# A change to a kernel

A Trainium2 kernel in raw Bass. Each change is traced through the code before it is run; then its result is given, and at the end why.

## The inputs

From the reference program:

~~~python
kernel_name = 'mk_decoder_postln_d4_seqx_r8_f91a09'
~~~

The reference program's inputs, by name, type and shape:

~~~text
x: float32 [16, 128, 256]
ctx_2048: float32 [16, 128, 256]
mask_BxS2_bk0: bool [16, 128]
L0_attn_Wq: float32 [256, 256]
L0_attn_Wk: float32 [256, 256]
L0_attn_Wv: float32 [256, 256]
L0_attn_Wo: float32 [256, 256]
L0_ffn_router_w: float32 [256, 16]
L0_ffn_router_b: float32 [16]
L0_ffn_expert_w: float32 [256, 256]
L0_ffn_expert_b: float32 [256]
L1_attn_w_qkvz: float32 [6144, 256]
L1_attn_w_ba: float32 [32, 256]
L1_attn_conv_w: float32 [4096, 4]
L1_attn_dt_bias: float32 [16]
L1_attn_A_log: float32 [16]
L1_attn_norm_weight: float32 [128]
L1_attn_w_out: float32 [256, 2048]
L1_xattn_time_decay: float32 [256]
L1_xattn_time_first: float32 [256]
L1_ffn_gate_w: float32 [16, 256]
L1_ffn_w_gate: float32 [16, 256, 176]
L1_ffn_w_up: float32 [16, 256, 176]
L1_ffn_w_down: float32 [16, 176, 256]
L1_ffn_sw_gate: float32 [256, 352]
L1_ffn_sw_up: float32 [256, 352]
L1_ffn_sw_down: float32 [352, 256]
L2_attn_wq: float32 [2048, 256]
L2_attn_wk: float32 [512, 256]
L2_attn_wv: float32 [512, 256]
L2_attn_wo: float32 [256, 2048]
L2_xattn_W_qkv: float32 [768, 256]
L2_xattn_W_o: float32 [256, 256]
L2_xattn_beta_q: float32 []
L2_xattn_beta_k: float32 []
L2_xattn_gate: float32 []
L2_xattn_log_tau: float32 []
L2_ffn_w_gate_up: float32 [1408, 256]
L2_ffn_w_down: float32 [256, 704]
L3_attn_w_qkv: float32 [256, 768]
L3_attn_b_qkv: float32 [768]
L3_attn_w_out: float32 [256, 256]
L3_attn_b_out: float32 [256]
L3_xattn_Wh: float32 [2, 128, 128]
L3_xattn_wg_w: float32 [256, 256]
L3_xattn_wo_w: float32 [256, 256]
L3_xattn_gn_gamma: float32 [256]
L3_xattn_gn_beta: float32 [256]
L3_ffn_w1: float32 [1024, 256]
L3_ffn_w2: float32 [256, 1024]
~~~

## The kernel

This version passes the check below. Parts that the changes do not touch are left out, as marked.

~~~python
from contextlib import ExitStack
import math
import numpy as np
import concourse.bass as bass
from concourse import mybir
F32 = mybir.dt.float32
BF16 = mybir.dt.bfloat16
U32 = mybir.dt.uint32
I32 = mybir.dt.int32
U8 = mybir.dt.uint8
ALU = mybir.AluOpType
ACT = mybir.ActivationFunctionType
AX = mybir.AxisListType
B, S, D = 16, 128, 256
DC = D // 128
TOK = B * S
GROUP = 4
NEG = -1.0e30
class Shared:
    def __init__(self, nc, ctx, dram):
        self.nc, self.dram = nc, dram
        self.turn_next = True
        def sb(name, shape, dt=F32):
            return ctx.enter_context(nc.sbuf_tensor(name, shape, dt))
        self.x = sb("x_tok", [128, B, D])
        self.xT = sb("x_chan", [128, DC, TOK])
        self.mem = sb("ctx_tok", [128, B, D])
        self.memT = sb("ctx_chan", [128, DC, TOK])
        self.ident = sb("ident", [128, 128])
        self.identb = sb("identb", [128, 128], BF16)
        self.ones = sb("ones", [128, 128])
        self.ahead = {}
        self.stats = sb("ln_stats_buf", [128, B, 6])
# ... lines 34 to 39 stand in the diff
        self.across_keys = nc.dram_tensor("l2x_keys_ahead", (128, DC * TOK), F32, kind="Internal").ap()
        self.across_vals = nc.dram_tensor("l2x_vals_ahead", (128, B * D), F32, kind="Internal").ap()
        self.ps = ctx.enter_context(nc.psum_tensor("banks", [128, 8, 512], F32))
def hold(ctx, g, sublayer):
    def part(t, at, *shape):
        flat = t[:, at:at + math.prod(shape)]
        if len(shape) == 1:
            return flat
        if len(shape) == 2:
            return flat.rearrange("p (a b) -> p a b", a=shape[0])
        return flat.rearrange("p (a b c) -> p a b c", a=shape[0], b=shape[1])
    if sublayer is layer1_wkv:
        first = ctx.enter_context(g.nc.sbuf_tensor("weights_ahead", [128, 2048], F32))
        g.ahead.update({
            "l1f_gw": part(first, 0, DC, 32), "l1f_consts": part(first, 64, 538), "l1f_swgu": part(first, 602, DC, 2, SHARED),
            "l2x_knobs": part(first, 512, 4)})
    if sublayer is layer1_moe:
        second = ctx.enter_context(g.nc.sbuf_tensor("more_weights_ahead", [128, 6144], F32))
        g.ahead.update({
            "l2a_wk": part(second, 0, DC, KV, 128), "l2a_wv": part(second, 1024, DC, KV * 128), "l2a_wq": part(second, 2048, DC, 16, 128),
            "l3a_w": part(second, 0, DC, 3 * D), "l3a_shifts": part(second, 1536, 4), "head_parity": part(second, 1540, 2),
            "l3x_gates": part(second, 0, B, D), "l3x_slopes0": part(second, 4096, GROUP, D), "l3x_slopes1": part(second, 5120, GROUP, D)})
class Layer:
    def __init__(self, nc, name):
        self.nc, self.name, self.ctx = nc, name, ExitStack()
        self.sems = []
    def __enter__(self):
# ... lines 67 to 72 left out
    def sb(self, name, shape, dt=F32):
        return self.ctx.enter_context(self.nc.sbuf_tensor(f"{self.name}_{name}", shape, dt))
# ... lines 75 to 77 left out
    def sem_set(self, names):
        return {n: self.sem(n) for n in names.split()}
# ... lines 80 to 126 left out
    V = g.nc.vector
# ... lines 128 to 151 left out
def per_tile(L, name, shape, dt=F32):
# ... lines 153 to 157 left out
def narrow_attention(nc, g, name, rotary):
# ... lines 159 to 161 left out
    with Layer(nc, name) as L:
# ... lines 163 to 184 left out
        s = L.sem_set("loaded w_loaded wo_loaded xT0_loaded xT1_loaded xT2_loaded xT3_loaded x_loaded ctx_loaded zeroed ones_made mask_made biased qk_proj v_proj qk_out v_out rope_products roped packed qT_out kT_out "
                      "scores filled maxed shifted exped probs_turned probs_out pv wide_out back inverted normed "
# ... lines 187 to 195 left out
        def _(sp):
            d = g.dram
# ... lines 198 to 202 left out
            if rotary:
                sp.dma_start(g.ident[:], d["ident"]).then_inc(s["loaded"], 16)
                sp.dma_start(ropes[:], d["ropes"]).then_inc(s["loaded"], 16)
            else:
                sp.dma_start(bias[:], d["l3a_bias"].broadcast_to([128, 4 * D])).then_inc(s["loaded"], 16)
                sp.dma_start(fill[:], d["causal_fill"]).then_inc(s["loaded"], 16)
            sp.dma_start(maskf[:], d["causal"]).then_inc(s["loaded"], 16)
# ... lines 210 to 219 left out
        def _(pool):
            nc.gpsimd.memset(rot[:], 0.0).then_inc(s["zeroed"], 1)
# ... lines 222 to 224 left out
            else:
                pool.wait_ge(s["loaded"], 48)
                nc.gpsimd.tensor_tensor(g.x[:], g.x[:], bc(bias[:, 3 * D:], 1, B), ALU.add).then_inc(s["biased"], 1)
        @block.scalar
        def _(act):
# ... lines 230 to 246 left out
            def exps(i, h):
                act.wait_ge(s["shifted"], 2 * i + h + 1)
                A(heads(probs, h), heads(shifted, h), ACT.Exp, scale=HD ** -0.5).then_inc(s["exped"], 1)
# ... lines 250 to 288 left out
        def _(v):
# ... lines 290 to 339 left out
            v.wait_ge(s["loaded"], 48)
# ... lines 341 to 343 left out
            v.wait_ge(s["zeroed"], 1)
# ... lines 345 to 367 left out
        def _(pe):
# ... lines 369 to 402 left out
            def turn_probs(i, h):
                pe.wait_ge(s["exped"], 2 * i + h + 1)
# ... lines 405 to 438 left out
            for i in range(3):
                project_qk(i)
                project_v(i)
                if i == 0:
                    pe.wait_ge(s["loaded"], 48)
# ... lines 444 to 474 left out
def layer0_cross(nc, g):
    QUADS = B // GROUP
    EARLY = 12
    with Layer(nc, "l0x") as L:
# ... lines 479 to 486 left out
        s = L.sem_set("next_loaded loaded capped any_made scores masked maxed lowered exped summed inverted probs_turned probs_out read added "
# ... lines 488 to 495 left out
        def _(sp):
            m = g.dram["mask"].rearrange("(a b) k -> a (b k)", a=1)
            sp.dma_start(valid8[:].rearrange("p b k -> p (b k)"), m.broadcast_to([128, B * 128])).then_inc(s["loaded"], 16)
            sp.dma_start(g.ahead["l0f_rw"][:], g.dram["l0f_rw"].rearrange("(c p) n -> p c n", p=128)).then_inc(s["next_loaded"], 16)
            sp.dma_start(g.ahead["l0f_rb"][:], g.dram["L0_ffn_router_b"].broadcast_to([128, ROUTED])).then_inc(s["next_loaded"], 16)
            sp.dma_start(g.ahead["l0f_ew"][:], g.dram["L0_ffn_expert_w"].rearrange("(c p) n -> p c n", p=128)).then_inc(s["next_loaded"], 16)
            sp.dma_start(g.ahead["l0f_eb"][:], g.dram["L0_ffn_expert_b"].broadcast_to([128, D])).then_inc(s["next_loaded"], 16)
            sp.wait_ge(s["next_loaded"], 64)
        @block.tensor
        def _(pe):
# ... lines 506 to 511 left out
            def turn_probs(q):
                pe.wait_ge(s["exped"], q + 1)
# ... lines 514 to 536 left out
        def _(v):
# ... lines 538 to 545 left out
            def inverted(q):
                v.wait_ge(s["exped"], q + 1)
# ... lines 548 to 559 left out
            v.wait_ge(s["loaded"], 16)
# ... lines 561 to 580 left out
        def _(act):
            A = nc.scalar.activation
            def exps(q):
                act.wait_ge(s["lowered"], q + 1)
                for i in range(q * GROUP, (q + 1) * GROUP):
                    ins = A(probs[:, i, :], sc[:, i, :], ACT.Exp, bias=rowmax[:, i:i + 1], scale=D ** -0.5, accum_out=rsum[:, i:i + 1])
                ins.then_inc(s["exped"], 1)
# ... lines 588 to 590 left out
            A(g.scratch[:], g.ones[:, 0:1], ACT.Exp)
# ... lines 592 to 606 left out
def layer0_ffn(nc, g):
    SEGS = 8
    LONG = TOK // SEGS
    with Layer(nc, "l0f") as L:
# ... lines 611 to 624 left out
        least = L.sb("least", [128, 1])
        above = L.sb("above", [128, LONG])
        equal = L.sb("equal", [128, LONG])
        place = L.sb("place", [128, LONG])
        counts = L.sb("counts", [128, 2])
        limit = L.sb("limit", [128, 1])
        gate = L.sb("gate", [128, LONG])
        wt = L.sb("wt", [128, 2 * SEGS])
        y = L.sb("y", [128, B, D])
        s = L.sem_set("consts_loaded next_loaded zeroed logits logits_out logits_turned chain exped score_turned score_out "
                      "best_made best_turned wide_made lists_made odd_out counted counts_summed gated weights wt_out expert expert_out biased "
                      "added ln_stats ln_mean ln_var ln_sqrt ln_inverted ln_lowered ln_applied ln_out x_turned x_turned_out")
        ps = g.ps
        shift = L.sb("shift", [128, B])
        EARLY = B // 2
        EXPERT_BANKS = (0, 1, 4, 5)
        lists = ps[:, 4:6, :].rearrange("p a (s k) -> p (a s) k", k=CHOSEN)
        block = L.block()
        def pair(n):
            return ps[:, EXPERT_BANKS[n % 4], :]
        @block.sync
        def _(sp):
            for t, name in ((same, "expert_same"), (ahead, "expert_ahead"), (pick, "segment_pick")):
                sp.dma_start(t[:], g.dram[name]).then_inc(s["consts_loaded"], 16)
            d = g.dram
            sp.dma_start(g.ahead["l1a_wp"][:].rearrange("p c n -> p (c n)"), d["l1a_wp"][0]).then_inc(s["next_loaded"], 16)
            sp.dma_start(g.ahead["l1a_wba"][:], d["l1a_wba"].rearrange("(c p) n -> p c n", p=128)).then_inc(s["next_loaded"], 16)
# ... lines 652 to 658 stand in the diff
            for n in range(B // 2):
                pool.wait_ge(s["expert_out"], n + 1)
                now = y[:, 2 * n:2 * n + 2, :]
                nc.gpsimd.tensor_tensor(now, now, bc(eb[:], 1, 2), ALU.add).then_inc(s["biased"], 1)
        @block.tensor
        def _(pe):
            def experts(n):
                if n >= 4:
                    pe.wait_ge(s["expert_out"], n - 3)
                for i in (2 * n, 2 * n + 1):
                    for c in range(DC):
                        mm = nc.tensor.matmul(pair(n)[:, i % 2 * D:(i % 2 + 1) * D], g.xT[:, c, i * 128:(i + 1) * 128],
                                              ew[:, c, :], start=c == 0, stop=c == 1)
                mm.then_inc(s["expert"], 1)
            for c in range(DC):
                for j in range(4):
                    mm = nc.tensor.matmul(ps[32 * j:32 * j + 32, 2, :], rw[:, c, :], g.xT[:, c, j * 512:(j + 1) * 512], start=c == 0, stop=c == 1)
            mm.then_inc(s["logits"], 1)
            experts(0)
            pe.wait_ge(s["logits_out"], 1)
            for t in range(4):
                mm = nc.tensor.transpose(ps[:, 3, t * 128:(t + 1) * 128], lgT[:, t * 128:(t + 1) * 128], g.ident[:])
            mm.then_inc(s["logits_turned"], 1)
            experts(1)
            experts(2)
            pe.wait_ge(s["chain"], 6)
# ... lines 685 to 708 left out
        def _(v):
            V = nc.vector
            count = [0]
            def link(ins):
                count[0] += 1
                ins.then_inc(s["chain"], 1)
                v.wait_ge(s["chain"], count[0])
# ... lines 716 to 724 left out
            v.wait_ge(s["exped"], 1)
# ... lines 726 to 756 left out
            V.tensor_scalar(above[:], score[:], least[:, 0:1], None, ALU.is_gt).then_inc(s["chain"], 1)
            V.tensor_scalar(equal[:], score[:], least[:, 0:1], None, ALU.is_equal).then_inc(s["chain"], 1)
            count[0] += 2
            v.wait_ge(s["chain"], count[0])
            V.tensor_reduce(counts[:, 0:1], above[:], AX.X, ALU.add).then_inc(s["counted"], 1)
            V.tensor_reduce(counts[:, 1:2], equal[:], AX.X, ALU.add).then_inc(s["counted"], 1)
            v.wait_ge(s["zeroed"], 1)
# ... lines 764 to 786 left out
        def _(act):
# ... lines 788 to 793 left out
            act.wait_ge(s["chain"], 3)
            nc.scalar.activation(lg[:], lg[:], ACT.Exp).then_inc(s["exped"], 1)
# ... lines 796 to 819 left out
def layer1_delta(nc, g):
    with Layer(nc, "l1a") as L:
# ... lines 822 to 851 left out
        s = L.sem_set(
            "rest_loaded wp_loaded wz_loaded wo_loaded wo_scaled zeroed const ba ba_out ba_turned gexp gln gate_chain gates_made "
            "proj tap conv_chain conv_done silu squared sums norm_ln norm_rs norm_out norm_in kq_normed "
# ... lines 855 to 890 left out
        def _(sp):
            d = g.dram
# ... lines 893 to 915 left out
            sp.wait_ge(s["zeroed"], 3)
# ... lines 917 to 962 left out
        def _(pool):
# ... lines 964 to 971 left out
            P.memset(y[:, 0:PITCH:BLK + 1], 1.0).then_inc(s["zeroed"], 1)
            P.memset(x0[:], 0.0).then_inc(s["zeroed"], 1)
            P.memset(xT0[:], 0.0).then_inc(s["zeroed"], 1)
# ... lines 975 to 985 left out
        def _(pe):
# ... lines 987 to 1071 left out
            def round_(i):
# ... lines 1073 to 1118 left out
                def next_sums():
                    if not more:
                        return
                    pe.wait_ge(s["squared"], i + 2)
# ... lines 1123 to 1172 left out
            pe.wait_ge(s["squared"], 1)
# ... lines 1174 to 1193 left out
        def _(act):
# ... lines 1195 to 1207 left out
            def squares(i):
# ... lines 1209 to 1211 left out
                A(sq[:], conv[:, 0:2, :], ACT.Square).then_inc(s["squared"], 1)
            def decay_exp(i, h):
                act.wait_ge(s["scanned"], 2 * i + h + 1)
                A(heads(e, h), heads(e, h), ACT.Exp).then_inc(s["decay_exp"], 1)
# ... lines 1216 to 1220 left out
            def norm_rs(i):
                act.wait_ge(s["norm_ln"], i + 1)
                A(lengths[:], lengths[:], ACT.Exp, scale=-0.5).then_inc(s["norm_rs"], 1)
# ... lines 1224 to 1226 left out
            def gate_norm(i):
# ... lines 1228 to 1230 left out
                A(rs[:], rs[:], ACT.Exp, scale=-0.5).then_inc(s["g_rs"], 1)
# ... lines 1232 to 1293 left out
            A(gt[0], gt[0], ACT.Exp, scale=-1.0).then_inc(s["gexp"], 1)
            A(gt[1], gt[1], ACT.Exp, scale=-1.0).then_inc(s["gexp"], 1)
            A(gates[:, 1, :], gates[:, 1, :], ACT.Exp).then_inc(s["gexp"], 1)
            tap(0, 1)
            act.wait_ge(s["gate_chain"], 6)
            A(gt[0], gt[0], ACT.Ln).then_inc(s["gln"], 1)
            for u in range(2, 4):
                tap(0, u)
            for u in range(2):
                silu(0, u)
            squares(0)
            norm_ln(0)
            norm_rs(0)
            act.wait_ge(s["gates_turned"], 1)
            A(turned, ps[:, 5, 0:256].rearrange("p (a n) -> p a n", a=2), ACT.Copy).then_inc(s["gates_out"], 1)
            for h in range(2):
                decay_exp(0, h)
            for i in range(ROUNDS):
                round_(i)
            act.wait_ge(s["ln_mean"], NB + 1)
            A(g.rstd[:, 0:NB], g.rstd[:, 0:NB], ACT.Sqrt).then_inc(s["ln_sqrt"], 1)
            for h in range(2):
                square(ROUNDS - 1, h)
            for h in range(2):
                now = slice(HALF * h, HALF * h + HALF)
                act.wait_ge(s["gsum"], 2 * ROUNDS - 1 + h)
                A(rs[:, now], ss[:, now], ACT.Sqrt, scale=1.0 / 128, bias=eps[:, 0:1]).then_inc(s["g_rs"], 1)
            for h in range(2):
                output_turned(ROUNDS - 1, h)
# ... lines 1323 to 1328 stand in the diff
            V = nc.vector
            count = [0]
            def link(ins):
                count[0] += 1
                ins.then_inc(s["gate_chain"], 1)
                v.wait_ge(s["gate_chain"], count[0])
            def convolve(i, first, step):
                for u in range(first, first + 2):
                    if step == 0:
                        v.wait_ge(s["tap"], 4 * i + u + 1)
                    else:
                        v.wait_ge(s["conv_chain"], 8 * i + 2 * first + 2 * (step - 1) + u % 2 + 1)
                    j = CONV - 2 - step
                    c = column(i, u)
                    t = conv[:, u, :].rearrange("p (b n) -> p b n", n=S)
                    V.scalar_tensor_tensor(t, raw[:, u, :, j:j + S], cw[:, c, j:j + 1], t, ALU.mult,
                                           ALU.add).then_inc(s["conv_done" if step == 2 else "conv_chain"], 1)
            v.wait_ge(s["const"], 2)
            v.wait_ge(s["ba_turned"], 1)
            ba = ps[:, 5, :].rearrange("p (b j n) -> p j b n", b=4, j=4)
            four = [t.rearrange("p (j b) n -> p j b n", j=4) for t in gt]
            link(V.tensor_copy(four[0], ba[:, :, :, 0:VH]))
            dt = bc(bc(gates[:, 0, :], 1, 4), 1, 4)
            link(V.tensor_tensor(four[2], ba[:, :, :, VH:2 * VH], dt, ALU.add))
            V.scalar_tensor_tensor(gt[1], gt[2], -1.0, gt[2], ALU.mult, ALU.max).then_inc(s["gate_chain"], 1)
            count[0] += 1
            v.wait_ge(s["gexp"], 3)
# ... lines 1356 to 1517 left out
            v.wait_ge(s["zeroed"], 3)
# ... lines 1519 to 1533 left out
                    V.bn_aggr(g.moments[:, t, :], g.stats[:, t, :]).then_inc(s["ln_mean"], 1)
                v.wait_ge(s["ln_mean"], done + NB)
                V.tensor_scalar(g.rstd[:, now], g.moments[:, now, 1], 1e-5, None, ALU.add).then_inc(s["ln_mean"], 1)
                v.wait_ge(s["ln_sqrt"], half + 1)
                V.reciprocal(g.rstd[:, now], g.rstd[:, now]).then_inc(s["ln_mean"], 1)
                if apply_now:
                    apply(half)
            def apply(half):
                v.wait_ge(s["ln_mean"], (NB + 2) * half + NB + 2)
                for t in range(NB * half, NB * half + NB):
                    V.tensor_scalar(g.x[:, t, :], g.x[:, t, :], g.moments[:, t, 0:1], g.rstd[:, t:t + 1],
                                    ALU.subtract, ALU.mult).then_inc(s["ln_out"], 1)
            layer_norm(0, False)
            for h in range(2):
                gate(last, h)
            for h in range(2):
                sum_gated(last, h)
            for h in range(2):
                now = rs[:, HALF * h:HALF * h + HALF]
                v.wait_ge(s["g_rs"], ROUNDS + h)
                V.reciprocal(now, now).then_inc(s["g_inverted"], 1)
                v.wait_ge(s["g_inverted"], h + 1)
                V.tensor_tensor(heads(go, h), heads(go, h), bc(now, 2, 128), ALU.mult).then_inc(s["normed"], 1)
            apply(0)
            for h in range(2):
                add(last, h)
            layer_norm(1, True)
# ... lines 1561 to 1568 stand in the diff
        fv = L.sb("fv", [128, TOK])
        less = L.sb("less", [128, DC])
        zero = L.sb("zero", [128, D])
        wh = L.sb("wh", [128, RH, 128])
# ... lines 1573 to 1579 stand in the diff
        START = -1.0e38
        QUADS = B // GROUP
        EARLY = B // 2
        shift = L.sb("shift", [128, B])
        HALF_TOK = TOK // 2
        AHEAD = 4 * QUADS
# ... lines 1586 to 1592 stand in the diff
        def piece(t, h):
# ... lines 1594 to 1601 stand in the diff
            sp.dma_start(whT[:].rearrange("p h n -> p (h n)"), g.dram["l3x_whT"]).then_inc(s["wh_loaded"], 16)
            sp.dma_start(g.mem[:].rearrange("p b d -> p (b d)"), g.dram["l1f_wd0"]).then_inc(s["wd_loaded"], 16)
            sp.wait_ge(s["zeroed"], 1)
            for n in range(2):
                sp.dma_start(g.moe_sums[n].rearrange("(t p) n -> p t n", p=128), bc(zero[:], 1, B + 1)).then_inc(s["sums_cleared"], 16)
            sp.dma_start(g.ahead["l1f_gw"][:].rearrange("p c n -> p (c n)"), g.dram["l1f_gw"]).then_inc(s["next_loaded"], 16)
            sp.dma_start(g.ahead["l1f_consts"][:], g.dram["l1f_consts"]).then_inc(s["next_loaded"], 16)
            sp.dma_start(g.ahead["l1f_swgu"][:].rearrange("p c h n -> p (c h n)"), g.dram["l1f_swgu"]).then_inc(s["next_loaded"], 16)
            for n in range(SENT):
                into = (g.across_keys, g.across_vals, g.vals_ahead, g.keys_ahead)[n // (RH * QUADS)]
                k = n % (RH * QUADS)
                sp.wait_ge(s["parcelled"], n + 1)
                sp.dma_start(into[:, k * 512:(k + 1) * 512], parcel[:, n % PARCELS, :]).then_inc(s[f"sent{n % PARCELS}"], 16)
            sp.wait_ge(s["sums_cleared"], 32)
            sp.wait_ge(s["wd_loaded"], 16)
            sp.wait_ge(s["next_loaded"], 48)
            for n in range(PARCELS):
                sp.wait_ge(s[f"sent{n}"], 16 * (SENT // PARCELS))
        @block.gpsimd
        def _(pool):
            nc.gpsimd.memset(zero[:], 0.0).then_inc(s["zeroed"], 1)
        @block.tensor
        def _(pe):
            pe.wait_ge(s["wh_loaded"], 32)
            for h in range(RH):
                mm = nc.tensor.matmul(ps[:, 2, h * 128:(h + 1) * 128], whT[:, h, :], whT[:, h, :], start=True, stop=True)
            mm.then_inc(s["squared"], 1)
            def parcels(first, stop):
                for n in range(first, stop):
                    h, q = n // QUADS % RH, n % QUADS
                    bank = ps[:, ahead_bank(n), :]
                    if n >= PARCELS:
                        pe.wait_ge(s["parcelled"], n - PARCELS + 1)
                    if n < AHEAD // 2:
                        for c in range(DC):
                            mm = nc.tensor.matmul(bank, wqx[:, c, h * 128:(h + 1) * 128], g.memT[:, c, q * 512:(q + 1) * 512], start=c == 0, stop=c == 1)
                    elif n < AHEAD:
                        for j in range(2):
                            t = 2 * (n - AHEAD // 2) + j
                            for c in range(DC):
                                mm = nc.tensor.matmul(bank[:, j * D:(j + 1) * D], g.memT[:, c, t * 128:(t + 1) * 128], wox[:, c, :], start=c == 0, stop=c == 1)
                    elif n < AHEAD + RH * QUADS:
                        for j in range(GROUP):
                            t = q * GROUP + j
                            mm = nc.tensor.matmul(bank[:, j * 128:(j + 1) * 128], g.memT[:, h, t * 128:(t + 1) * 128], wh[:, h, :], start=True, stop=True)
                    else:
                        pe.wait_ge(s["square_out"], 1)
                        mm = nc.tensor.matmul(bank, square[:, h, :], g.memT[:, h, q * 512:(q + 1) * 512], start=True, stop=True)
                    mm.then_inc(s["made"], 1)
            def turn_y(first, stop):
                for n in range(first, stop):
                    if n < QUADS:
                        pe.wait_ge(s["y_made"], 1)
                    else:
                        pe.wait_ge(s["y_made"], 2 + n % QUADS // 2)
                        pe.wait_ge(s["added"], n - QUADS + 1)
                    for j in range(GROUP):
                        t = n % QUADS * GROUP + j
                        mm = nc.tensor.transpose(ps[:, 2 + n % QUADS, j * 128:(j + 1) * 128],
# ... lines 1661 to 1669 stand in the diff
        @block.scalar
        def _(act):
            A = nc.scalar.activation
            def slopes(c):
                act.wait_ge(s["slopes_made"], 1)
                if c:
                    act.wait_ge(s["top_made"], c)
                A(decay[:], g.xT[:, c, :], ACT.Identity, scale=0.0, bias=td[:, c:c + 1]).then_inc(s["slopes"], 1)
            def parcels(first, stop):
                for n in range(first, stop):
                    act.wait_ge(s["made"], n + 1)
# ... lines 1681 to 1688 stand in the diff
            parcels(0, SLOTS[0])
            for c in range(DC):
                act.wait_ge(s["fresh_arg"], c + 1)
                A(fresh[:], fresh[:], ACT.Exp).then_inc(s["fresh_made"], 1)
                act.wait_ge(s["keep_arg"], c + 1)
                A(keep[:], keep[:], ACT.Exp, scale=-1.0).then_inc(s["keep_made"], 1)
                if c == 0:
                    slopes(1)
                    act.wait_ge(s["knots_made"], 1)
                A(new[:, c], gap[:], ACT.Relu, bias=less[:, c:c + 1], scale=-1.0).then_inc(s["new_arg"], 1)
                A(old[:, c], gap[:], ACT.Relu, bias=tf[:, c:c + 1]).then_inc(s["old_arg"], 1)
                act.wait_ge(s["new_arg"], c + 1)
                A(new[:, c], new[:, c], ACT.Exp, scale=-1.0).then_inc(s["new_made"], 1)
                act.wait_ge(s["old_arg"], c + 1)
                A(old[:, c], old[:, c], ACT.Exp, scale=-1.0).then_inc(s["old_made"], 1)
                if c == 0:
                    parcels(SLOTS[0], SLOTS[1])
                if c:
                    parcels(SLOTS[2], SLOTS[3])
                    A(g.scratch[:], g.ones[:, 0:1], ACT.Ln)
                for h in range(2):
                    act.wait_ge(s["den_made"], 2 * c + h + 1)
                    A(piece(den, h), piece(den, h), ACT.Ln).then_inc(s["den_ln"], 1)
                for h in range(2):
                    act.wait_ge(s["den_ln"], 2 * c + h + 1)
                    A(piece(den, h), piece(den, h), ACT.Exp, scale=-1.0).then_inc(s["den_inverted"], 1)
                if c == 0:
                    parcels(SLOTS[1], SLOTS[2])
                else:
                    parcels(SLOTS[3], SLOTS[4])
# ... lines 1719 to 1724 left out
        def _(v):
            V = nc.vector
            count = [0]
            def link(ins):
                count[0] += 1
                ins.then_inc(s["chain"], 1)
                v.wait_ge(s["chain"], count[0])
            starts = slice(0, TOK, S)
            now = slice(1, TOK + 1)
            def find_gap(c):
                k = g.xT[:, c, :]
                v.wait_ge(s["slopes"], c + 1)
                link(V.memset(decay[:, starts], START))
                V.tensor_tensor_scan(top[:, now], decay[:], k, 0.0, ALU.add, ALU.max).then_inc(s["top_made"], 1)
                v.wait_ge(s["top_made"], c + 1)
                link(V.tensor_tensor(gap[:], k, top[:, 0:TOK], ALU.subtract))
                link(V.memset(gap[:, starts], -START))
            def weights_of_state(c):
                w = td[:, c:c + 1]
                V.tensor_scalar(fresh[:], gap[:], w, 0.0, ALU.subtract, ALU.min).then_inc(s["fresh_arg"], 1)
                V.tensor_scalar(keep[:], gap[:], w, 0.0, ALU.subtract, ALU.max).then_inc(s["keep_arg"], 1)
            def scans(c):
                v.wait_ge(s["fresh_made"], c + 1)
                V.tensor_tensor(fv[:], fresh[:], g.memT[:, c, :], ALU.mult).then_inc(s["fv_made"], 1)
                v.wait_ge(s["keep_made"], c + 1)
                V.tensor_tensor_scan(bb[:, now], keep[:], fresh[:], 0.0, ALU.mult, ALU.add).then_inc(s["b_scanned"], 1)
                v.wait_ge(s["fv_made"], c + 1)
                V.tensor_tensor_scan(aa[:, now], keep[:], fv[:], 0.0, ALU.mult, ALU.add).then_inc(s["a_scanned"], 1)
                v.wait_ge(s["b_scanned"], c + 1)
                v.wait_ge(s["a_scanned"], c + 1)
            def add_quad(n):
                c, t = n // QUADS, n % QUADS * GROUP
# ... lines 1757 to 1765 stand in the diff
            find_gap(0)
            weights_of_state(0)
            scans(0)
            v.wait_ge(s["old_made"], 1)
            link(V.tensor_tensor(den[:], old[:, 0], bb[:, 0:TOK], ALU.mult))
            V.tensor_tensor(den[:], den[:], new[:, 0], ALU.add).then_inc(s["den_made"], 2)
            V.tensor_tensor(qv[:], new[:, 0], g.memT[:, 0, :], ALU.mult).then_inc(s["qv_made"], 1)
            link(V.tensor_tensor(num[:], old[:, 0], aa[:, 0:TOK], ALU.mult))
            v.wait_ge(s["qv_made"], 1)
            V.tensor_tensor(num[:], num[:], qv[:], ALU.add).then_inc(s["num_made"], 1)
            find_gap(1)
            weights_of_state(1)
            scans(1)
            v.wait_ge(s["num_made"], 1)
            v.wait_ge(s["den_inverted"], 2)
            V.tensor_tensor(num[:], num[:], den[:], ALU.mult).then_inc(s["y_made"], 1)
            v.wait_ge(s["old_made"], 2)
            v.wait_ge(s["y_made"], 1)
            for h in range(2):
# ... lines 1785 to 1796 stand in the diff
            for n in range(QUADS, DC * QUADS):
                add_quad(n)
                for t in range(n % QUADS * GROUP, n % QUADS * GROUP + GROUP):
                    dve_stats(v, g, t, (s["added"], n + 1), s["ln_stats"])
                if n == QUADS + 1:
                    dve_moments(v, g, s, 0, EARLY)
                if n == QUADS + 2:
                    dve_invert(v, g, s, 0, EARLY, 1)
                    dve_lower(v, g, s, shift, 0, EARLY)
            dve_moments(v, g, s, EARLY, B)
            dve_invert(v, g, s, EARLY, B, 2)
            dve_apply(v, g, s, EARLY, B)
EXPERTS, TOP, INNER, SHARED = 16, 4, 176, 352
ROUND = 12582912.0
CAP = 128
def layer1_moe(nc, g):
    QUADS = B // GROUP
    CHUNKS = (128, 128, SHARED - 256)
    SLOT_HI, SLOT_LO = 8, 16
    RING = 8
    EARLY = 12
    BATCH = EXPERTS // 4
    with Layer(nc, "l1f") as L:
        consts = g.ahead["l1f_consts"]
        tables = L.sb("tables", [128, 512], BF16)
        gw = g.ahead["l1f_gw"]
        swgu = g.ahead["l1f_swgu"]
# ... lines 1824 to 1838 left out
        before = L.sb("before", [128, EXPERTS, B + 1], BF16)
# ... lines 1840 to 1867 left out
        s = L.sem_set("next_loaded swd_loaded tabled score_padded taken_padded restart_ones restart_made oneb_made zeroed "
                      "logits logits_out logits_turned chain exped taken_made scanned counted hi_made lo_made tokens_made "
# ... lines 1870 to 1879 left out
        def _(sp):
            d = g.dram
            sp.dma_start(rows_by_tile[:, 0:B, 0:D], g.x[:]).then_inc(s["x_put"], 16)
            sp.wait_ge(s["zeroed"], 1)
# ... lines 1884 to 1901 left out
            sp.dma_start(g.ahead["l2a_wk"][:], d["l2a_wk"].rearrange("(c p) (h n) -> p c h n", p=128, h=KV)).then_inc(s["next_loaded"], 16)
            sp.dma_start(g.ahead["l2a_wv"][:], d["l2a_wv"].rearrange("(c p) n -> p c n", p=128)).then_inc(s["next_loaded"], 16)
            sp.dma_start(g.ahead["l2a_wq"][:], d["l2a_wq"].rearrange("(c p) (h n) -> p c h n", p=128, h=16)).then_inc(s["next_loaded"], 16)
            sp.dma_start(g.memT[:].rearrange("p c t -> p (c t)"), g.across_keys).then_inc(s["restored"], 16)
            sp.wait_ge(s["next_loaded"], 48)
            sp.wait_ge(s["restored"], 16)
        @block.gpsimd
        def _(pool):
            P = nc.gpsimd
            P.memset(score[:, :, EXPERTS:], 2.0).then_inc(s["score_padded"], 1)
            P.memset(zero[:], 0.0).then_inc(s["zeroed"], 1)
# ... lines 1913 to 2035 left out
        def _(act):
# ... lines 2037 to 2043 left out
            act.wait_ge(s["chain"], 2)
            A(score[:, :, 0:EXPERTS], score[:, :, 0:EXPERTS], ACT.Exp).then_inc(s["exped"], 1)
# ... lines 2046 to 2085 left out
        def _(v):
            V = nc.vector
            count = [0]
            def link(ins):
                count[0] += 1
                ins.then_inc(s["chain"], 1)
                v.wait_ge(s["chain"], count[0])
# ... lines 2093 to 2103 left out
            v.wait_ge(s["exped"], 1)
# ... lines 2105 to 2208 left out
            stats(0, 8, (s["chain"], count[0]))
# ... lines 2210 to 2220 left out
def layer2_all(nc, g):
    with Layer(nc, "l2a") as L:
# ... lines 2223 to 2262 left out
        s = L.sem_set("loaded w_loaded next_loaded staged queries keys values q_out k_out v_out vals_moved scores maxed "
                      "masked lowered exped rs normed probs_turned probs_out pv o_out out added "
# ... lines 2265 to 2301 left out
        def _(sp):
            d = g.dram
            sp.dma_start(maskf[:], d["window"]).then_inc(s["loaded"], 16)
            sp.dma_start(wo[:], d["l2a_wo"].rearrange("(h p) n -> p h n", p=128)).then_inc(s["w_loaded"], 16)
            sp.dma_start(knobs[:], d["l2x_knobs"].broadcast_to([128, 4])).then_inc(s["next_loaded"], 16)
# ... lines 2307 to 2332 left out
        def _(act):
# ... lines 2334 to 2346 left out
            def exps(i, h):
                act.wait_ge(s["lowered"], i * 2 + (h + 1))
                for k in range(h * HALF_HEADS, (h + 1) * HALF_HEADS):
                    ins = A(probs[:, k, :], masked[:, k, :], ACT.Exp, bias=rowmax[:, k:k + 1], scale=128 ** -0.5, accum_out=rsum[:, k:k + 1])
                ins.then_inc(s["exped"], 1)
# ... lines 2352 to 2365 left out
            def exps_x(j):
# ... lines 2367 to 2369 left out
                A(px[:], sx[:], ACT.Exp, bias=negmax[:, 0:1]).then_inc(s["exped_x"], 1)
# ... lines 2371 to 2417 left out
            def step(i):
# ... lines 2419 to 2427 left out
                if i == 0:
                    act.wait_ge(s["next_loaded"], 16)
                    A(ex[:, 2:3], knobs[:, 2:3], ACT.Exp, scale=-1.0).then_inc(s["knobs_exp"], 1)
                    A(ex[:, 3:4], knobs[:, 3:4], ACT.Exp).then_inc(s["knobs_exp"], 1)
# ... lines 2432 to 2476 left out
                if i <= B:
                    A(spare[:, 0:1], g.ones[:, 0:1], ACT.Exp)
# ... lines 2479 to 2488 left out
        def _(v):
# ... lines 2490 to 2503 left out
            def normalise(i, h):
                rs = rsum[:, h * HALF_HEADS:(h + 1) * HALF_HEADS]
                v.wait_ge(s["exped"], i * 2 + (h + 1))
# ... lines 2507 to 2597 left out
            def make_coef():
                v.wait_ge(s["knobs_exp"], 2)
                chain = [0]
                def after(ins):
                    chain[0] += 1
                    ins.then_inc(s["coef_chain"], 1)
                    v.wait_ge(s["coef_chain"], chain[0])
# ... lines 2605 to 2678 left out
            v.wait_ge(s["loaded"], 16)
# ... lines 2680 to 2862 left out
        def sb(part, shape, dt=F32):
            return ctx.enter_context(nc.sbuf_tensor(f"{name}_{part}", shape, dt))
# ... lines 2865 to 2871 left out
def quantised_ffn(nc, g, wt):
# ... lines 2873 to 2875 left out
    QUADS = B // GROUP
    EARLY = 12
    with Layer(nc, wt.name) as L:
# ... lines 2879 to 2892 left out
        s = L.sem_set("next_loaded const chain x_scaled xq_done xq_turned xqT_done up gu_done act_done h_product h_max h_scale h_inverse "
# ... lines 2894 to 3015 left out
        def _(v):
            V = nc.vector
            count = [0]
            def link(ins):
                count[0] += 1
                ins.then_inc(s["chain"], 1)
                v.wait_ge(s["chain"], count[0])
# ... lines 3023 to 3093 left out
def layer3_attention(nc, g):
    HALF_HEADS = HEADS // 2
    RING = 4
    QUADS = B // GROUP
    EARLY = 12
    TILES = 4
    with Layer(nc, "l3a") as L:
# ... lines 3101 to 3118 left out
        s = L.sem_set("loaded wo_loaded next_loaded shifts_made ones_made mask_made biased qk_proj qk_out v_proj v_out "
                      "scores filled maxed shifted exped probs_turned probs_out pv wide_out back inverted normed "
# ... lines 3121 to 3131 left out
        def _(sp):
            d = g.dram
            sp.dma_start(bias[:], d["l3a_bias"].broadcast_to([128, 2 * D])).then_inc(s["loaded"], 16)
            sp.dma_start(fill[:], d["causal_fill"]).then_inc(s["loaded"], 16)
            sp.dma_start(maskf[:], d["causal"]).then_inc(s["loaded"], 16)
            sp.dma_start(wo[:].rearrange("p c n -> p (c n)"), d["l3a_wo"]).then_inc(s["wo_loaded"], 16)
            sp.dma_start(g.memT[:].rearrange("p c t -> p (c t)"), g.keys_ahead).then_inc(s["next_loaded"], 16)
            sp.dma_start(g.mem[:].rearrange("p b d -> p (b d)"), g.vals_ahead).then_inc(s["next_loaded"], 16)
            sp.wait_ge(s["next_loaded"], 32)
        @block.gpsimd
        def _(pool):
            nc.gpsimd.tensor_tensor(k_shift[:], bc(shifts[:, 2:4], 2, 2), bc(parity[:], 1, 2), ALU.mult).then_inc(s["shifts_made"], 1)
            nc.gpsimd.memset(vals[:], 1.0).then_inc(s["ones_made"], 1)
            pool.wait_ge(s["loaded"], 48)
            nc.gpsimd.tensor_tensor(g.x[:], g.x[:], bc(bias[:, D:], 1, B), ALU.add).then_inc(s["biased"], 1)
        @block.scalar
        def _(act):
# ... lines 3149 to 3159 left out
            def exps(i, h):
                act.wait_ge(s["shifted"], 2 * i + h + 1)
                A(heads(probs, h), heads(shifted, h), ACT.Exp, scale=HD ** -0.5).then_inc(s["exped"], 1)
# ... lines 3163 to 3203 left out
        def _(v):
# ... lines 3205 to 3243 left out
            v.wait_ge(s["loaded"], 48)
# ... lines 3245 to 3248 left out
            for i in range(B):
                if i:
                    v.wait_ge(s["exped"], 2 * i)
# ... lines 3252 to 3272 left out
        def _(pe):
# ... lines 3274 to 3305 left out
            def turn_probs(i, n):
                pe.wait_ge(s["exped"], 2 * i + n // 2 + 1)
# ... lines 3308 to 3344 left out
            for n in range(TILES):
                project_qk(n)
                if n == 1:
                    pe.wait_ge(s["loaded"], 48)
# ... lines 3349 to 3384 left out
def layer3_retention(nc, g):
    QUADS = B // GROUP
    EARLY = 12
    with Layer(nc, "l3x") as L:
# ... lines 3389 to 3398 left out
        slopes = [g.ahead[f"l3x_slopes{n}"] for n in range(2)]
        rstd = L.sb("rstd", [128, B])
        oT = L.sb("oT", [128, B, DC, 128])
        s = L.sem_set("w_loaded gb_loaded scores chain read read_out gate gate_out sloped offset "
# ... lines 3403 to 3407 left out
        def _(sp):
            d = g.dram
# ... lines 3410 to 3415 left out
        def _(pool):
            P = nc.gpsimd
            pool.wait_ge(s["gb_loaded"], 32)
            for q in range(QUADS):
# ... lines 3420 to 3423 left out
                P.tensor_tensor(slopes[q % 2][:], quad, bc(gb[:, 0, :], 1, GROUP), ALU.mult).then_inc(s["sloped"], 1)
# ... lines 3425 to 3427 left out
        def _(pe):
# ... lines 3429 to 3444 left out
            def attend(q):
                if q == 0:
                    pe.wait_ge(s["chain"], 4)
# ... lines 3448 to 3527 left out
        def _(v):
            V = nc.vector
            count = [0]
            def link(ins):
                count[0] += 1
                ins.then_inc(s["chain"], 1)
                v.wait_ge(s["chain"], count[0])
# ... lines 3535 to 3546 left out
            def group_gated(q):
# ... lines 3548 to 3551 left out
                for t in range(t0, t1):
                    ins = V.scalar_tensor_tensor(o[:, t, :], o[:, t, :], g.moments[:, t, 0:1], slopes[q % 2][:, t - t0, :], ALU.subtract, ALU.mult)
# ... lines 3554 to 3602 left out
def build_decoder(nc, dram, out, sublayers):
    with ExitStack() as ctx:
        g = Shared(nc, ctx, dram)
        g.out = out
        early, delta = ExitStack(), ExitStack()
        for n, sublayer in enumerate(sublayers):
            if sublayer is layer0_cross:
                for name, shape in (("wp", [128, DC, 512]), ("wba", [128, DC, 2 * VH]), ("cw", [128, QKV, CONV]), ("gates", [128, 3, VH])):
                    g.ahead[f"l1a_{name}"] = delta.enter_context(nc.sbuf_tensor(f"l1a_{name}", shape, F32))
                for name, shape in (("rw", [128, DC, 32]), ("rb", [128, ROUTED]), ("ew", [128, DC, D]), ("eb", [128, D])):
                    g.ahead[f"l0f_{name}"] = early.enter_context(nc.sbuf_tensor(f"l0f_{name}", shape, F32))
# ... lines 3614 to 3656 left out
def layouts(a):
# ... lines 3658 to 3677 left out
    for n in ("L1_xattn_time_first", "L1_xattn_time_decay"):
# ... lines 3679 to 3711 left out
def kernel(**inputs):
# ... lines 3713 to 3717 left out
    arrays, dram = {}, {}
    for name, a in {**layouts(inputs), **shape_constants()}.items():
# ... lines 3720 to 3722 left out
        dram[name] = nc.dram_tensor(f"in_{name}_dram", a.shape, dt, kind="ExternalInput").ap()
    out = nc.dram_tensor("out_0_dram", (B, S, D), _mybir.dt.float32, kind="ExternalOutput").ap()
    build_decoder(nc, dram, out, SUBLAYERS)
    r = _run(nc, [arrays], core_ids=[0])
    return r.results[0]["out_0_dram"]
~~~

## The check

Each version is built for the chip and then run in the instruction-level simulator with its race detector on. The run must end, and the outputs must be finite and agree with the reference within bounds. A version can fail by a data race, a semaphore race, a deadlock, NaN or inf, wrong values, a read of memory that it has not written, or a refusal by the build. The simulator fills memory that was never written with NaN and refuses most reads of bytes that still belong to an earlier tile.

## Change 1, to the kernel above

~~~diff
--- before.py
+++ after.py
@@ -34,6 +34,7 @@
         self.moments = sb("ln_moments_buf", [128, B, 2])
         self.rstd = sb("ln_rstd_buf", [128, B])
         self.scratch = sb("ln_scratch", [128, 1])
+        self.fading = sb("fading", [128, 2 * DC])
         self.moe_sums = [nc.dram_tensor(f"moe_sums{n}", (TOK + 128, D), F32, kind="Internal").ap() for n in range(2)]
         self.keys_ahead = nc.dram_tensor("l3x_keys_ahead", (128, RH * TOK), F32, kind="Internal").ap()
         self.vals_ahead = nc.dram_tensor("l3x_vals_ahead", (128, RH * TOK), F32, kind="Internal").ap()
@@ -652,7 +653,9 @@
             sp.dma_start(g.ahead["l1a_cw"][:], d["l1a_conv"].rearrange("(k p) j -> p k j", p=128)).then_inc(s["next_loaded"], 16)
             for n, name in enumerate(("l1a_dt", "l1a_alog")):
                 sp.dma_start(g.ahead["l1a_gates"][:, n, :], d[name].broadcast_to([128, VH])).then_inc(s["next_loaded"], 16)
-            sp.wait_ge(s["next_loaded"], 80)
+            sp.dma_start(g.fading[:, 0:DC], d["L1_xattn_time_first"]).then_inc(s["next_loaded"], 16)
+            sp.dma_start(g.fading[:, DC:], d["L1_xattn_time_decay"]).then_inc(s["next_loaded"], 16)
+            sp.wait_ge(s["next_loaded"], 112)
         @block.gpsimd
         def _(pool):
             nc.gpsimd.memset(zeros[:], 0.0).then_inc(s["zeroed"], 1)
@@ -1323,6 +1326,7 @@
             act_turn_x(act, g, s["x_turned"], s["x_turned_out"], 0, TURNS // 2)
             act.wait_ge(s["ln_mean"], 2 * NB + 3)
             A(g.rstd[:, NB:B], g.rstd[:, NB:B], ACT.Sqrt).then_inc(s["ln_sqrt"], 1)
+            A(g.fading[:, DC:], g.fading[:, DC:], ACT.Exp)
             act_turn_x(act, g, s["x_turned"], s["x_turned_out"], TURNS // 2, TURNS)
         @block.vector
         def _(v):
@@ -1561,8 +1565,7 @@
 PARCELS = 4
 def layer1_wkv(nc, g):
     with Layer(nc, "l1x") as L:
-        tf = L.sb("tf", [128, DC])
-        td = L.sb("td", [128, DC])
+        tf, td = g.fading[:, 0:DC], g.fading[:, DC:2 * DC]
         decay, gap, fresh, keep, num, den, qv = (L.sb(n, [128, TOK]) for n in "decay gap fresh keep num den qv".split())
         old, new = (L.sb(n, [128, DC, TOK]) for n in "old new".split())
         top, aa, bb = (L.sb(n, [128, TOK + 1]) for n in "top aa bb".split())
@@ -1573,7 +1576,7 @@
         whT = L.sb("whT", [128, RH, 128])
         square = L.sb("square", [128, RH, 128])
         parcel = L.sb("parcel", [128, PARCELS, 512])
-        s = L.sem_set("wx_loaded wh_loaded squared square_out made parcelled sent0 sent1 sent2 sent3 loaded next_loaded zeroed sums_cleared wd_loaded exped slopes_made knots_made slopes chain top_made fresh_arg keep_arg new_arg old_arg fresh_made keep_made new_made old_made "
+        s = L.sem_set("wx_loaded wh_loaded squared square_out made parcelled sent0 sent1 sent2 sent3 next_loaded zeroed sums_cleared wd_loaded slopes_made knots_made slopes chain top_made fresh_arg keep_arg new_arg old_arg fresh_made keep_made new_made old_made "
                       "fv_made a_scanned b_scanned qv_made num_made den_made den_ln den_inverted y_made y_turned added "
                       "ln_stats ln_mean ln_var ln_sqrt ln_inverted ln_lowered ln_applied ln_out x_turned x_turned_out")
         ps = g.ps
@@ -1586,7 +1589,7 @@
         SENT = AHEAD + 2 * RH * QUADS
         wqx = old[:, 1, 0:DC * D].rearrange("p (c n) -> p c n", c=DC)
         wox = old[:, 1, DC * D:2 * DC * D].rearrange("p (c n) -> p c n", c=DC)
-        SLOTS = (3, 7, 17, 22, SENT)
+        SLOTS = (3, 7, 17, 29, SENT)
         block = L.block()
         def ahead_bank(n):
             return (6, 7, 0, 1)[n % PARCELS]
@@ -1594,8 +1597,6 @@
             return t[:, h * HALF_TOK:(h + 1) * HALF_TOK]
         @block.sync
         def _(sp):
-            sp.dma_start(tf[:], g.dram["L1_xattn_time_first"]).then_inc(s["loaded"], 16)
-            sp.dma_start(td[:], g.dram["L1_xattn_time_decay"]).then_inc(s["loaded"], 16)
             sp.dma_start(old[:, 1, 0:DC * D], g.dram["l2x_wq"]).then_inc(s["wx_loaded"], 16)
             sp.dma_start(old[:, 1, DC * D:2 * DC * D], g.dram["l2x_wo"]).then_inc(s["wx_loaded"], 16)
             sp.dma_start(wh[:].rearrange("p h n -> p (h n)"), g.dram["l3x_wh"]).then_inc(s["wh_loaded"], 16)
@@ -1661,9 +1662,9 @@
                                                  num[:, t * 128:(t + 1) * 128], g.ident[:])
                     mm.then_inc(s["y_turned"], 1)
             pe.wait_ge(s["wx_loaded"], 32)
-            parcels(0, SLOTS[2] + PARCELS)
+            parcels(0, SLOTS[3])
             turn_y(0, QUADS)
-            parcels(SLOTS[2] + PARCELS, SENT)
+            parcels(SLOTS[3], SENT)
             turn_y(QUADS, DC * QUADS)
             pe_turn_x(pe, g, s["ln_applied"], s["x_turned"], s["x_turned_out"], stop=TURNS // 2)
             pe_turn_x(pe, g, s["ln_out"], s["x_turned"], s["x_turned_out"], first=TURNS // 2, elsewhere=EARLY)
@@ -1681,8 +1682,6 @@
                     if n >= PARCELS:
                         act.wait_ge(s[f"sent{n % PARCELS}"], 16 * (n // PARCELS))
                     A(parcel[:, n % PARCELS, :], ps[:, ahead_bank(n), :], ACT.Copy).then_inc(s["parcelled"], 1)
-            act.wait_ge(s["loaded"], 32)
-            A(td[:], td[:], ACT.Exp).then_inc(s["exped"], 1)
             slopes(0)
             act.wait_ge(s["squared"], 1)
             A(square[:].rearrange("p h n -> p (h n)"), ps[:, 2, 0:RH * 128], ACT.Copy).then_inc(s["square_out"], 1)
@@ -1757,9 +1756,8 @@
                 v.wait_ge(s["y_turned"], n + 1)
                 x4 = g.x[:, t:t + GROUP, c * 128:(c + 1) * 128]
                 V.tensor_tensor(x4, x4, ps[:, 2 + n % QUADS, :].rearrange("p (t e) -> p t e", t=GROUP), ALU.add).then_inc(s["added"], 1)
-            v.wait_ge(s["exped"], 1)
-            V.tensor_scalar(td[:], td[:], -1.0, None, ALU.mult).then_inc(s["slopes_made"], 1)
-            V.tensor_scalar(less[:], tf[:], -1.0, None, ALU.mult).then_inc(s["knots_made"], 1)
+            V.tensor_scalar(td, td, -1.0, None, ALU.mult).then_inc(s["slopes_made"], 1)
+            V.tensor_scalar(less[:], tf, -1.0, None, ALU.mult).then_inc(s["knots_made"], 1)
             link(V.memset(aa[:, 0:1], 0.0))
             link(V.memset(bb[:, 0:1], 0.0))
             link(V.memset(top[:, 0:1], START))
@@ -1785,12 +1783,12 @@
                 link(V.tensor_tensor(piece(den, h), piece(old[:, 1], h), bb[:, h * HALF_TOK:(h + 1) * HALF_TOK], ALU.mult))
                 V.tensor_tensor(piece(den, h), piece(den, h), piece(new[:, 1], h), ALU.add).then_inc(s["den_made"], 1)
             V.tensor_tensor(qv[:], new[:, 1], g.memT[:, 1, :], ALU.mult).then_inc(s["qv_made"], 1)
-            for n in range(QUADS):
-                add_quad(n)
             v.wait_ge(s["qv_made"], 2)
             for h in range(2):
                 link(V.tensor_tensor(piece(num, h), piece(old[:, 1], h), aa[:, h * HALF_TOK:(h + 1) * HALF_TOK], ALU.mult))
                 link(V.tensor_tensor(piece(num, h), piece(num, h), piece(qv, h), ALU.add))
+            for n in range(QUADS):
+                add_quad(n)
             for h in range(2):
                 v.wait_ge(s["den_inverted"], 2 + h + 1)
                 V.tensor_tensor(piece(num, h), piece(num, h), piece(den, h), ALU.mult).then_inc(s["y_made"], 1)
~~~

### Trace

1. The diff, in order.
 - `Shared` gains `self.fading`, `[128, 2 * DC]` = `[128, 4]` fp32, 16 bytes a partition.
 - `layer0_ffn`, sync queue: two DMAs into `g.fading[:, 0:2]` and `[:, 2:4]` on `next_loaded`; the wait goes from 80 to 112.
 - `layer1_delta`, scalar queue: an in-place Exp of `g.fading[:, DC:]`, with no increment, between a Sqrt and `act_turn_x`.
 - `layer1_wkv`: the buffers `tf` and `td` become slices of `g.fading`; semaphores `loaded` and `exped` go, with their two DMAs, the scalar wait and Exp, and the vector wait on `exped`.
 - `SLOTS[3]` goes from 22 to 29; PE splits `parcels` at `SLOTS[3]` instead of `SLOTS[2] + PARCELS` = 21.
 - Vector: `td`, `tf` lose `[:]`; the four `add_quad(n)` of channel 0 move below the first two `num` steps of channel 1.

2. Counts in `layer0_ffn`. The transfers on `next_loaded` are `l1a_wp`, `l1a_wba`, `l1a_cw`, dt and alog, five of 16 = 80; with two more, 7 * 16 = 112. The full increment of each DMA is awaited by `sp.wait_ge(s["next_loaded"], 112)`. The DRAM sources are the two tensors that formerly filled `[128, DC]` buffers, so the shapes match. This closes.

3. Who writes `g.fading` before each read? The DMAs are in l0f, the Exp in l1a, and the reads in l1x. The code closing a layer is left out, but existing data cross layers the same way: `g.ahead["l1f_gw"]` is awaited only by sync at the end of l1x and then used in l1f. For the Exp, the question is whether an instruction without an increment is finished before l1x's `V.tensor_scalar(td, td, -1.0, ...)`. That depends on the end of the block, whose code is not printed. No printed line shows a fault, so a small doubt stays here. In l1a itself no printed line touches `fading` besides the Exp, and its scalar neighbours work on `g.rstd` and on turned x.

4. Operands in l1x. `tf` and `td` are slices; `td[:, c:c + 1]` and `tf[:, c:c + 1]` slice them again, giving `[128, 1]` fp32 operands in SBUF, legal as a scalar-engine bias and a vector pointer scalar. Scalar's `slopes(c)` waits `slopes_made` 1 after the negation of `td`. Vector's own `weights_of_state(c)` comes after `v.wait_ge(s["slopes"], c + 1)`, and `slopes` follows `slopes_made`, so its read of `td` is ordered. `less` is read by scalar after `knots_made`. No printed line still uses `loaded` or `exped` in this layer. Closed.

5. Does the new parcel split deadlock? `QUADS` = 4, `AHEAD` = 16; `into` has four entries of `RH * QUADS` parcels, and `AHEAD // 2` = 8 is one entry's worth, so `RH` = 2 and `SENT` = 32. Scalar drains parcels 0-2, 3-6, 7-16, then 17-28 in c = 1, then 29-31. PE makes 0-28 before `turn_y(0, QUADS)`.
 - First: n = 0 to 3 have no wait.
 - Middle: n = 20 waits `parcelled` 17, which scalar reaches at the end of c = 0.
 - Last: n = 28 waits `parcelled` 25, inside scalar's c = 1 batch, while scalar's parcel 24 needs from PE only `made` 25. Scalar's 28 needs `made` 29, which PE reaches.
 Scalar gets to that batch through `fresh_arg` 2, `keep_arg` 2, `new_arg` 2 and `old_arg` 2. Vector's `weights_of_state(1)` needs `slopes` 2, issued in c = 0; `find_gap(1)` comes after `num_made`, which needs `old_made` 1. None needs `turn_y`. PE then waits `y_made` 1, which needs `scans(1)` and `den_inverted` 2, both upstream. No cycle.

6. The parcel weights sit in `old[:, 1]`. Scalar overwrites `old[:, 1]` in c = 1, after parcels through n = 16, so after `made` 17; the last reader of `wqx` or `wox` is n = 15. Closed. Bank 2 holds the `squared` result: scalar copies it before parcel 0, and `turn_y(0)` writes bank 2 after PE has waited `square_out` 1 at n = 24. Closed too.

7. The moved `add_quad` block. `add_quad(n)` holds `v.wait_ge(s["y_turned"], n + 1)`. Besides ordering the read of PSUM bank 2 + n, that wait told vector that PE had finished reading `num`. Question: what now holds vector back from rewriting `num`?
 PE in `turn_y(0, QUADS)`: `pe.wait_ge(s["y_made"], 1)`, then 16 transposes whose input is `num[:, t * 128:(t + 1) * 128]`, t = 0 to 15, the whole 2048 columns.
 Vector after `y_made` 1: waits `old_made` 2 and `y_made` 1, writes `den` in two halves, writes `qv`, waits `qv_made` 2, then issues `link(V.tensor_tensor(piece(num, 0), piece(old[:, 1], 0), aa[...], ALU.mult))`. That writes columns 0 to 1023; h = 1 writes 1024 to 2047. The waits passed are `old_made` (scalar), `y_made`, `qv_made` and `chain` (vector itself). `y_turned` is not among them.

8. Could an indirect path still order it? `old_made` 2 comes from scalar before `parcels(17, 29)`, and scalar's progress to it needs only `made` 17 from PE, well before `turn_y`. `den_made` 3 and 4 are increments by vector. `den_inverted` 3 is waited only after the moved `add_quad` loop. So no chain runs from any transpose of `turn_y(0, QUADS)` to the `num` write. Conversely PE's transposes wait only for `y_made` 1, which the write does not precede. The pair is unordered: a PE read of `num` against a vector write of `num`.
 The `y_turned` waits in the moved `add_quad(0..3)` come after both halves have been multiplied and added, too late.

9. Timing. PE reaches `turn_y` only after its n = 28, so only once scalar is eight parcels into the c = 1 batch, each also held by the `sent` waits. Vector has five operations after `old_made` 2 before its first `num` write. The transposes may therefore well see channel 1 numerators, giving wrong values, but the unordered pair exists on every schedule.

10. Remaining place: `turn_y(QUADS, 8)` waits `y_made` 2 + n % 4 // 2 and `added` n - 3, so banks 2 to 5 are reused after `add_quad(n - 4)`. The later multiplication by `den` comes after `add_quad(3)`, so it is ordered. Closed.

11. Weighing: the unsignalled Exp rests on unseen layer-end code and is probably harmless. The moved block leaves a write-after-read on `num` with no order at all, independent of schedule. Wrong values could follow, but the race detector should meet the conflict as soon as the two accesses occur. The forecast is a failure by a data race on `num` between `turn_y(0, QUADS)` and the channel 1 product.

Verdict before the run: it fails with a data race (chance of passing: 4 in 100).

### Result

The version failed with a data race.

~~~text
RaceCondition: Single-core race (core 0)
WRITE(l1x_num) without proper synchronization with prior op READ(l1x_num) which is PE instruction #6049, but this WRITE is only synchronized with PE instructions through #6015.
Prior Instruction I-13087 :  PE Matmult wait:S[l1x_y_made]>=1 out=[dt.float32@banks_set+1024:[[4096, 128], [1, 128]]] in=[dt.float32@ident_set:[[128, 128], [1, 128]], dt.float32@l1x_num_set:[[2048, 128], [1, 128]]] start_tensor_calc=True stop_tensor_calc=True is_transpose=True tile_size=(128, 128) tile_position=(0, 0) 
Current Instruction I-13424 : DVE TensorTensor wait:S[l1x_qv_made]>=2 out=[dt.float32@l1x_num_set:[[2048, 128], [1, 1024]]] in=[dt.float32@l1x_old_set+2048:[[4096, 128], [1, 1024]], dt.float32@l1x_aa_set:[[2049, 128], [1, 1024]]] op=AluOpType.mult  update:S[l1x_chain]++1
~~~

## Trying a fix

Step 7 found it: PE #6049 is a `turn_y(0, QUADS)` transpose reading `num`; I-13424 is the moved product, holding only `qv_made` 2. Each half needs its own transposes finished, so `y_turned` 2, then 4, must precede the writes; `add_quad` can stay where it was moved.

~~~diff
--- before.py
+++ after.py
@@ -1786,4 +1786,5 @@
             v.wait_ge(s["qv_made"], 2)
             for h in range(2):
+                v.wait_ge(s["y_turned"], QUADS // 2 * (h + 1))
                 link(V.tensor_tensor(piece(num, h), piece(old[:, 1], h), aa[:, h * HALF_TOK:(h + 1) * HALF_TOK], ALU.mult))
                 link(V.tensor_tensor(piece(num, h), piece(num, h), piece(qv, h), ALU.add))
~~~

Half 0 of `num` is columns 0 to 1023, tiles 0 to 7, read by turns 0 and 1; count 2 covers them, and count 4 covers half 1. PE reaches those turns through parcel 28 without needing `den_made` 3 or `added`, so the earlier wait closes no cycle. The unsignalled Exp on `fading` precedes the reported write and was not reported. A later hidden fault in l1x is the remaining, small risk. Chance of passing: 92 in 100.

The patched version passed the check.

The run confirms that the added waits close the reported race; the patched version was not run on a chip. The patch cures it half by half, each product now waiting for the transposes that read its half; the rest of the change stays. In the cause, "the moved product" is wrong: the diff moved `add_quad`. The message prints `qv_made` 2 as the one wait on I-13424; earlier on its queue vector had also passed `old_made` 2 and `y_made` 1, and none of these reports a transpose.

## Why change 1 failed

A wait that starts a reader does not report that the reader has finished. Before the change, `add_quad`'s `v.wait_ge(s["y_turned"], n + 1)` also protected `num` from being rewritten.

The rule comes from the code and the message; the Trainium skill's page "Trainium Architecture — The Big Picture" adds that engines run independently and unsynchronised access to one memory is a real hazard. A chip could transpose channel 1 values in place of channel 0's; this was not run.

The trace in hindsight. Steps 7 and 8 decided it, and both hold. Recounted and sound: 112, `parcelled` 17 and 25, `made` 17, five vector operations.

Step 3's Exp without an increment rested on left-out layer-end code. The patched version keeps it, the 29 split, the `fading` buffer and the later place of `add_quad`, so the simulator accepts all four together; that settles nothing about the chip. The failed run reported the race alone, so step 9's wrong values were not seen.

To carry over. When a block holding a semaphore wait is moved later on its queue, list every buffer the awaited engine was reading or writing, and check that each conflicting access that now comes before the wait is still ordered after that engine's access, by a wait on its completion or through a chain of other waits.
